# A change to a kernel

A Trainium2 kernel in raw Bass. Each change is traced through the code before it is run; then its result is given, and at the end why.

## The inputs

The reference program's inputs, by name, type and shape:

~~~text
L0_attn_query: float32 [1, 1024, 256]
L0_attn_kv_k: float32 [32, 128, 256]
L0_attn_kv_v: float32 [32, 128, 256]
L0_attn_Wq: float32 [256, 256]
L0_attn_Wo: float32 [256, 256]
L0_ffn_router_w: float32 [8, 256]
L0_ffn_w1: float32 [8, 256, 64]
L0_ffn_w2: float32 [8, 64, 256]
L0_ffn_w3: float32 [8, 256, 64]
L0_c: float32 [1, 256]
L0_wmod: float32 [256, 1536]
L1_attn_key: float32 [2, 256, 256]
L1_attn_value: float32 [2, 256, 256]
L1_attn_Wqkv: float32 [768, 256]
L1_attn_Wproj: float32 [256, 256]
L1_attn_bproj: float32 [256]
L1_ffn_ln1_w: float32 [256]
L1_ffn_ln2_w: float32 [256]
L1_ffn_wq: float32 [256, 2048]
L1_ffn_wk: float32 [256, 2048]
L1_ffn_wv: float32 [256, 2048]
L1_ffn_wo: float32 [2048, 256]
L1_ffn_gate_w: float32 [16, 256]
L1_ffn_eg_w: float32 [16, 176, 256]
L1_ffn_eu_w: float32 [16, 176, 256]
L1_ffn_ed_w: float32 [16, 256, 176]
L1_ffn_sg_w: float32 [352, 256]
L1_ffn_su_w: float32 [352, 256]
L1_ffn_sd_w: float32 [256, 352]
L1_c: float32 [1, 256]
L1_wmod: float32 [256, 1536]
~~~

## The kernel

This version passes the check below. Parts that the changes do not touch are left out, as marked.

~~~python
from contextlib import ExitStack
import numpy as np
import concourse.bass as bass
from concourse import mybir
F32 = mybir.dt.float32
BF16 = mybir.dt.bfloat16
F32R = mybir.dt.float32r
ALU = mybir.AluOpType
ACT = mybir.ActivationFunctionType
AX = mybir.AxisListType
P = 128
T = 1024
# ... lines 13 to 33 left out
    def sb(self, name, shape, dt=F32):
        return self.ctx.enter_context(self.nc.sbuf_tensor(f"{self.tag}_{name}", shape, dt))
    def sem(self, name):
        self.sems.append(self.nc.alloc_semaphore(name=f"{self.tag}_{name}"))
        return self.sems[-1]
# ... lines 39 to 49 left out
class Merge:
    PARTS = ((0, 8, 0), (8, DIRECT[0], 1))
    PIECES = ((0, 8), (8, 12), (12, DIRECT[0]))
    STEPS = 20
    PAIRS = 12
    def __init__(self, room, psum, ident, o_dram, den_dram, o_stored, o_full, o_out, s1_free, chunks, o, w_dram, gate, x, bias_dram=None):
        self.psum, self.ident, self.o_dram, self.den_dram, self.w_dram = psum, ident, o_dram, den_dram, w_dram
        self.o_stored, self.o_full, self.o_out, self.s1_free, self.chunks = o_stored, o_full, o_out, s1_free, chunks
        self.o, self.gate, self.x, self.bias_dram = o, gate, x, bias_dram
        sb, sem = room.sb, room.sem
# ... lines 60 to 73 left out
        self.w_clear, self.w_loaded, self.w_gated, self.sel_ready = sem("w_clear"), sem("w_loaded"), sem("w_gated"), sem("sel_ready")
# ... lines 75 to 77 left out
    def rows(self, n):
        lo, hi, c = self.PARTS[n]
        return slice(0, HD * (hi - lo))
    def den_rows(self, n):
        lo, hi, c = self.PARTS[n]
        return slice(0, 8 * (hi - lo))
    def place(self, lo, hi):
        n = 0 if lo < self.PARTS[0][1] else 1
        first = self.PARTS[n][0]
# ... lines 87 to 90 left out
        for lo, hi in self.PIECES + ((DIRECT[0], H),):
# ... lines 92 to 95 left out
    def store(self, sp, u):
        h, half = u // 2, u % 2
        lo, hi = next(piece for piece in self.PIECES if piece[0] <= h < piece[1])
# ... lines 99 to 104 left out
    def store_reciprocals(self, sp, n):
        lo, hi, c = self.PARTS[n]
# ... lines 107 to 112 left out
        for lo, hi in self.PIECES:
# ... lines 114 to 116 left out
    def load_den(self, sp, lo, hi):
# ... lines 118 to 120 left out
        by_row = self.piece_dram(lo, hi).rearrange("(g r) h (c n) -> r (h c) g n", r=32, n=P)
# ... lines 122 to 128 left out
    def add_den(self, pool, n):
        rows = self.den_rows(n)
        pool.wait_ge(self.den_loaded[n], 16 * (1 + n))
        for g in (1, 2, 3):
            if g > 1:
                pool.wait_ge(self.den_steps[n], g - 1)
            first = self.den4[rows, n, 0, :] if g == 1 else self.den[rows, n, :]
            pool.tensor_tensor(self.den[rows, n, :], first, self.den4[rows, n, g, :], ALU.add).then_inc(self.den_steps[n], 1)
        pool.wait_ge(self.den_steps[n], 3)
    def add_sums(self, pool, n, strips):
        rows, c = self.rows(n), self.PARTS[n][2]
        pool.wait_ge(self.sums_loaded[n], 64 * (1 + n))
        for g in strips:
            if g > 1:
                pool.wait_ge(self.sum_steps[n], g - 1)
            first = self.o4[rows, c, 0, :] if g == 1 else self.o[rows, c, :]
# ... lines 145 to 168 left out
    def select(self, dve):
        by_strip = self.ident[:, :].rearrange("p (g r) -> p r g", r=32)
        for n in range(2):
            dve.tensor_reduce(self.w_direct[:, n, D:D + 1], by_strip[:, HD:HD + 1, :], AX.X, ALU.add).then_inc(self.sel_ready, 1)
# ... lines 173 to 180 left out
    def add_out(self, dve, k):
        bank = k % 4
# ... lines 183 to 185 left out
        if self.is_pair(k):
            i = k - self.PAIRS
            dve.wait_ge(self.out_free, 8 + 2 * i + 2 if i < 2 else 2 * i + 2)
            dve.tensor_tensor(self.x[:, 2 * i:2 * i + 2, :], self.x[:, 2 * i:2 * i + 2, :],
                              self.psum[:, bank, :].rearrange("p (a n) -> p a n", n=D), ALU.add).then_inc(self.out_free, 1)
            return
        t = self.tile_of(k)
        dve.reciprocal(self.rec_token[:, k:k + 1], self.psum[:, bank, D:D + 1]).then_inc(self.token_ready, 1)
# ... lines 194 to 196 left out
        dve.scalar_tensor_tensor(self.x[:, t, :], self.psum[:, bank, 0:D], self.rec_token[:, k:k + 1], self.x[:, t, :],
                                 ALU.mult, ALU.add).then_inc(self.out_free, 1)
    def product(self, pe, k):
        bank = k % 4
        if k == 0:
            pe.wait_ge(self.s1_free, self.chunks)
            pe.wait_ge(self.w_gated, 2)
            pe.wait_ge(self.sel_ready, 2)
        if k >= 4:
            pe.wait_ge(self.out_free, k - 3)
        if self.is_pair(k):
            i = k - self.PAIRS
            if i == 0:
                for ready in self.o_ready:
                    pe.wait_ge(ready, 1)
            deep = self.rows(1)
            for a in range(2):
                token, out = slice((2 * i + a) * P, (2 * i + a + 1) * P), self.psum[:, bank, a * D:(a + 1) * D]
                pe.matmul(out, self.o[:, 0, token], self.w[:, 0, :], start=(a == 0), stop=False)
                mm = pe.matmul(out, self.o[deep, 1, token], self.w[deep, 1, :], start=False, stop=(a == 1))
            mm.then_inc(self.out_full, 1)
            return
        t, n = self.tile_of(k), int(k >= 8)
        pe.wait_ge(self.o_full, 2 * DIRECT[n] + t // 4 + 1)
        pe.matmul(self.psum[:, bank, 0:D + 1], self.o_out[:, 2 * n + t // 4, (t % 4) * P:(t % 4 + 1) * P], self.w_direct[:, n, :],
                  start=True, stop=True).then_inc(self.out_full, 1)
class Attention:
    def __init__(self, nc, ctx, psum, ident, ident_bf, tag, nkt, nb, o_dram, k_dram=None, v_dram=None, v_sb=None):
        self.nc, self.psum, self.ident, self.ident_bf, self.nkt, self.nb = nc, psum, ident, ident_bf, nkt, nb
# ... lines 226 to 239 left out
        sb, sem = room.sb, room.sem
# ... lines 241 to 243 left out
        self.k_rows = sb("k_rows", [P, nb, self.per_strip], F32R)
        self.q_rows = sb("q_rows", [P, nb, T], F32R)
# ... lines 246 to 249 left out
        self.zeros = sb("zeros", [P, nkt * HD], F32)
        self.one = sb("one", [P, 1], F32)
# ... lines 252 to 256 left out
        self.k_set = sem("k_set")
        self.k_loaded = sem("k_loaded")
        self.k_high = sem("k_high")
        self.k_split = sem("k_split")
        self.q_loaded = [sem(f"q_loaded{b}") for b in range(nb)]
        self.v_loaded = sem("v_loaded")
        self.v_ready = sem("v_ready")
        self.zeros_ready = sem("zeros_ready")
        self.table_loaded = sem("table_loaded")
# ... lines 266 to 273 left out
        self.q_set = sem("q_set")
# ... lines 275 to 299 left out
    def load_k(self, sp, h):
        keys = self.k_dram[HD * h:HD * h + HD, :]
        for n in range(2):
            part = keys[:, n * self.per_strip:(n + 1) * self.per_strip]
            at = STRIP * n
            for row in range(0, MROW, HD):
                sp.dma_start(self.k_in[at + row:at + row + HD, :], part).then_inc(self.k_loaded, 16)
    def load_v(self, sp, h):
        sp.dma_start(self.v_in[:, :], self.v_dram[h, :, :]).then_inc(self.v_loaded, 16)
    def split_keys(self, pool, h):
        b = h % self.nb
        pool.wait_ge(self.k_loaded, 96 * (h + 1))
        pool.tensor_tensor(self.k_rows[:, b, :], self.k_in[:, :], self.zeros[:, 0:1].broadcast_to([P, self.per_strip]),
                           ALU.add).then_inc(self.k_high, 1)
# ... lines 314 to 319 left out
    def copy_v(self, pool, h):
        b = h % self.nb
        if self.v_sb is None:
# ... lines 323 to 326 left out
        if h >= self.nb:
# ... lines 328 to 335 stand in the diff
        pool.memset(self.v_ext[:, :, :, HD:HD + 1], 1.0).then_inc(self.v_const, 1)
    def first_keys(self, pool):
        pool.memset(self.k_in[:, :], 1.0).then_inc(self.k_set, 1)
# ... lines 339 to 353 stand in the diff
        raw = self.v_sb is None
        first_heads = min(nb, 3)
        in_slots = sum(len(self.steps_after(u, g)) for u in range(us) for g in range(groups))
        def heads_split(u):
            return min(H, self.early + u + 1, nb + u // 2)
# ... lines 359 to 369 stand in the diff
            got = first_heads
            if raw:
# ... lines 372 to 378 left out
            sent = self.early + 1 if raw else H
            for u in range(2 * DIRECT[0]):
                sp.wait_ge(self.o_full, u + 1)
                merge.store(sp, u)
# ... lines 383 to 389 stand in the diff
                    self.load_k(sp, sent)
# ... lines 391 to 412 left out
            if front is not None:
                sp.wait_ge(front.extra_loaded, 16)
        @block.gpsimd
        def _(pool):
            def split_max(u):
# ... lines 418 to 425 left out
                pool.tensor_tensor(bf[:, :, :, MROW], neg, zero, ALU.add).then_inc(self.max_steps, 1)
# ... lines 427 to 429 left out
                pool.tensor_tensor(bf[:, :, :, MROW + 1], rest, zero, ALU.add).then_inc(self.max_steps, 1)
# ... lines 431 to 433 left out
            pool.wait_ge(self.zeros_ready, 1)
# ... lines 435 to 443 left out
            else:
                split_max(0)
                pool.wait_ge(projection.v_taken, TT)
# ... lines 447 to 476 left out
        def _(pe):
            def first_wait(n):
# ... lines 479 to 481 left out
                if c == 0 and u % 2 == 0:
                    h = u // 2
                    pe.wait_ge(self.q_loaded[h % nb], 16 * q_loads * (h // nb + 1))
# ... lines 485 to 504 left out
            def turn_maxima(u):
                b, half, bank = (u // 2) % nb, u % 2, self.bank_of(self.turn_at)
# ... lines 507 to 536 left out
            def slot(u, g):
                j = group * g
                one = u * steps + 2 * g + ahead
# ... lines 540 to 542 left out
                if one < self.chunks:
                    first_wait(one)
                    first_half(one, 1)
                    first_half(one, 0).then_inc(self.s1_full, 1)
# ... lines 547 to 557 left out
                for k in steps_here[:1]:
                    merge.product(pe, k)
# ... lines 560 to 563 left out
                elif u > 0:
                    pv_group(u - 1, groups - 1)
# ... lines 566 to 577 stand in the diff
            if front is not None:
                front.banks_free(pe)
# ... lines 580 to 584 left out
            for k in range(in_slots, merge.STEPS):
                merge.product(pe, k)
        @block.vector
        def _(dve):
# ... lines 589 to 605 left out
            dve.tensor_copy(self.ident_r[:, :], self.ident[:, :]).then_inc(self.turn_const, 1)
# ... lines 607 to 629 left out
        def _(act):
            def put_row(u):
# ... lines 632 to 646 stand in the diff
            act.wait_ge(self.table_loaded, 1)
            put_row(0)
            for u in range(us):
                for j in range(nkt):
# ... lines 651 to 656 left out
                    act.activation(self.probs[:, p % self.pring, :], psum[:, self.bank_of(self.filling(j)), :],
                                   ACT.Exp).then_inc(self.exp_done, 1)
LN_EPS = 1e-5
RMS_EPS = 1e-6
class Front:
# ... lines 662 to 665 left out
    def __init__(self, room, psum, space, ident, ident_bf, mod_col, mod_row, gates, x, h_t, wq):
        self.psum, self.ident, self.ident_bf, self.mod_col, self.mod_row, self.gates = psum, ident, ident_bf, mod_col, mod_row, gates
        self.x, self.h_t, self.wq = x, h_t, wq
        space = space[:, :, :, :].rearrange("p c g t -> p (c g t)")
        self.wmod = space[:, 0:24 * D].rearrange("p (l c n) -> p l c n", l=2, c=DC)
        self.xn = space[:, 24 * D:(24 + TT) * D].rearrange("p (t n) -> p t n", n=D)
        sb, sem = room.sb, room.sem
        self.c = sb("c", [P, 2 * DC])
        self.c_exp = sb("c_exp", [P, 2 * DC])
# ... lines 675 to 680 stand in the diff
        self.var = sb("var", [P, TT])
        self.rstd = sb("rstd", [P, TT])
# ... lines 683 to 685 left out
        self.w_loaded = [sem(f"w_loaded{i}") for i in range(3)]
        self.exp_ready, self.silu_steps, self.ones_ready, self.wide_ready = (sem(n) for n in ("exp_ready", "silu_steps", "ones_ready", "wide_ready"))
# ... lines 688 to 695 left out
    def register(self, block, attention, c_dram, wmod_dram, ident_dram, x_dram, extra_dram, extra, wq_dram):
        first = 2 * D
        @block.sync
        def _(sp):
# ... lines 700 to 713 stand in the diff
        @block.gpsimd
        def _(pool):
# ... lines 716 to 727 stand in the diff
                    pe.wait_ge(self.even_ready, t // 2 + 1)
                else:
                    pe.wait_ge(self.odd_ready, t // 2 + 1)
                for c in range(DC):
                    mm = pe.transpose(self.psum[:, 2 * c + t // 4, (t % 4) * P:(t % 4 + 1) * P],
                                      self.xn[:, t, c * P:(c + 1) * P], self.ident[:, :])
# ... lines 734 to 737 left out
        def _(dve):
            done = [0]
            def step(ins, n=1):
# ... lines 741 to 746 stand in the diff
            dve.wait_ge(self.silu_steps, 1)
            dve.reciprocal(self.c_exp[:, :], self.c_exp[:, :]).then_inc(self.silu_steps, 1)
# ... lines 749 to 760 left out
            dve.tensor_scalar(self.var[:, :], self.mv[:, :, 1], LN_EPS, None, ALU.add).then_inc(self.var_ready, 1)
            dve.wait_ge(self.cols_full, 1)
            dve.tensor_copy(self.mod_col[:, 0:2], self.psum[:, self.COL_BANK, 0:2]).then_inc(self.cols_taken, 1)
            dve.tensor_scalar(self.mod_col[:, 2:4], self.psum[:, self.COL_BANK, 2:4], 1.0, None, ALU.add).then_inc(self.cols_taken, 1)
# ... lines 765 to 771 left out
        @block.scalar
        def _(act):
# ... lines 774 to 780 stand in the diff
                act.activation(self.c_wide[:, i, :], self.ones[:, :], ACT.Identity, scale=self.c_silu[:, i:i + 1]).then_inc(self.wide_ready, 1)
            act.wait_ge(self.id_loaded, 16)
            act.activation(self.ident_bf[:, :], self.ident[:, :], ACT.Copy).then_inc(self.id_cast, 1)
# ... lines 784 to 811 left out
    def later_products(self, pe, n):
# ... lines 813 to 818 left out
        layer = (self.COLS if kind == "col" else self.ROWS)[i][0]
        pe.wait_ge(self.w_loaded[1 + layer], 16)
# ... lines 821 to 826 stand in the diff
        act.wait_ge(self.later_full, 1)
# ... lines 828 to 835 left out
    def make_gates(self, pool, spare):
# ... lines 837 to 841 left out
        pool.tensor_scalar(spare[:, :], spare[:, :], -1.0, None, ALU.add).then_inc(self.gate_steps, 1)
# ... lines 843 to 849 left out
def load_all(eng, loads, loaded):
    for dst, src in loads:
# ... lines 852 to 860 stand in the diff
    with ExitStack() as ctx:
# ... lines 862 to 873 left out
        block = r.block()
# ... lines 875 to 878 left out
        def _(dve):
# ... lines 880 to 884 left out
            def statistics(src, rms, eps, nth):
# ... lines 886 to 897 left out
                dve.tensor_scalar(var[:, :], v, eps, None, ALU.add).then_inc(var_ready, 1)
# ... lines 899 to 906 left out
            if two:
# ... lines 908 to 912 left out
                for t in range(TT):
                    dve.wait_ge(steps, done[0] - TT + t + 1)
                    dve.scalar_tensor_tensor(h_nat[:, t, :], xs[:, t, :], rstd[:, t:t + 1], bias_row, ALU.mult,
                                             ALU.add).then_inc(steps, 1)
# ... lines 917 to 940 left out
        def _(act):
# ... lines 942 to 944 left out
            for i in range(2):
                act.wait_ge(turned, 4 * i + 4)
                for c in range(DC):
                    act.activation(h_t[:, c, i * 512:(i + 1) * 512], psum[:, 2 * c + i, :], ACT.Identity,
                                   scale=scale_col[:, c:c + 1],
                                   bias=bias_col[:, c:c + 1] if bias_col is not None else 0.0).then_inc(taken, 1)
            act.wait_ge(taken, 4)
class Projection:
    def __init__(self, room, psum, h_t, w, names, highs, lows, v_sb=None):
        self.psum, self.h_t, self.w, self.names, self.highs, self.lows, self.v_sb = psum, h_t, w, names, highs, lows, v_sb
        sem = room.sem
        self.full, self.high_done, self.low_done = sem("full"), sem("high_done"), sem("low_done")
        self.v_full, self.v_taken = (sem("v_full"), sem("v_taken")) if v_sb is not None else (None, None)
        self.pieces = [(i, c, half) for c in range(DC) for i in range(len(highs)) for half in range(2)]
# ... lines 959 to 964 stand in the diff
                pe.wait_ge(self.low_done, n - 3)
            if front is not None:
                front.tokens_ready(pe, half)
# ... lines 968 to 971 left out
    def value_products(self, pe, t):
        if t >= 4:
            pe.wait_ge(self.v_taken, t - 3)
        else:
            pe.wait_ge(self.low_done, len(self.pieces) - 3 + t)
        for k in range(DC):
            mm = pe.matmul(self.psum[:, 4 + t % 4, 0:D], self.h_t[:, k, t * P:(t + 1) * P], self.w[:, k, self.names - 1, :],
                           start=(k == 0), stop=(k == DC - 1))
        mm.then_inc(self.v_full, 1)
    def banks_free(self, pe):
        if self.v_sb is not None:
# ... lines 983 to 991 stand in the diff
    def values(self, act):
        for t in range(self.tiles):
# ... lines 994 to 996 left out
    def low_parts(self, dve):
        for n, (i, c, half) in enumerate(self.pieces):
            cut = slice(half * 512, (half + 1) * 512)
            dve.wait_ge(self.high_done, n + 1)
            dve.scalar_tensor_tensor(self.lows[i][:, c, cut], self.psum[:, 4 + n % 4, :], 0.25 if i == 0 else 1.0, self.highs[i][:, c, cut],
                                     ALU.mult, ALU.subtract).then_inc(self.low_done, 1)
def route(nc, psum, tag, h_t, w, ident, ident_bf, n_exp, top, n_rows, cw_dram=None, cw_sb=None):
    with ExitStack() as ctx:
# ... lines 1005 to 1014 left out
        block = r.block()
# ... lines 1016 to 1035 left out
        def _(act):
            act.wait_ge(less_ready, 1)
            act.activation(e[:, :, :], s[:, :, :], ACT.Exp).then_inc(exp_ready, 1)
# ... lines 1039 to 1072 left out
def experts_low(nc, psum, h_bf, w_in, w2_in, cw_t, ident, ident_bf, gate, x):
    ff, hid = 64, 512
    mt = hid // P
    with ExitStack() as ctx:
# ... lines 1077 to 1088 left out
        add = r.sb("add", [P, 2, 2 * D])
# ... lines 1090 to 1093 left out
        block = r.block()
# ... lines 1095 to 1181 left out
def add_gated(dve, psum, bank, y_full, add, add_done, gate, x, x_done):
    for i in range(TT // 2):
# ... lines 1184 to 1190 left out
        dve.tensor_tensor(x[:, 2 * i:2 * i + 2, :], x[:, 2 * i:2 * i + 2, :],
                          add[:, i % 2, :].rearrange("p (a n) -> p a n", n=D), ALU.add).then_inc(x_done, 1)
    dve.wait_ge(x_done, TT // 2)
FH, FD = 16, 128
EXPERTS, TOP, HIDDEN = 16, 6, 176
# ... lines 1196 to 1198 left out
PARTS = [(0, 0), (0, 1), (1, 0)]
FF_SCALE = 1.0 / float(np.sqrt(np.float32(FD)))
def wide_attention(nc, psum, t_t, qk_in, wv_in, wo_in, qk_dram, wv_dram, wo_dram, mask_dram, ident, x2):
# ... lines 1202 to 1206 left out
    slots = TT
# ... lines 1208 to 1210 left out
    with ExitStack() as ctx:
# ... lines 1212 to 1216 left out
        q_t = r.sb("q_t", [P, 2, 2, T], F32R)
        k_t = r.sb("k_t", [P, 2, 2, T], F32R)
        v = r.sb("v", [P, 2, TT, 2, FD], F32R)
        probs = r.sb("probs", [P, 2, T])
# ... lines 1221 to 1235 stand in the diff
        turned, pt_hi, pt_lo = r.sem("turned"), r.sem("pt_hi"), r.sem("pt_lo")
        av_full, ao_hi, ao_lo = r.sem("av_full"), r.sem("ao_hi"), r.sem("ao_lo")
        rec_done, wo_full, wo_taken = r.sem("rec_done"), r.sem("wo_full"), r.sem("wo_taken")
        block = r.block()
        def bank_pair(i):
            return psum[:, 2 * (i % 2):2 * (i % 2) + 2, :].rearrange("p a n -> p (a n)")
        def walk(eng, slot):
            many = 4 * slots
# ... lines 1244 to 1277 left out
        def _(sp):
            sp.dma_start(mask[:, :], mask_dram).then_inc(mask_loaded, 16)
            def load(dst, src, loaded):
                sp.dma_start(dst[:, :], src).then_inc(loaded, 16)
# ... lines 1282 to 1296 left out
        def _(pool):
            def split(it, n, each, parts, par, src, size, loaded, hi, lo, used=None):
                if n >= 1:
                    pool.wait_ge(loaded, it * (16 * each) + 16 * n)
                if used:
                    pool.wait_ge(*used)
                pool.tensor_tensor(parts[:, par, 0, :], src[:, :], zero[:, :].broadcast_to([P, size]), ALU.add).then_inc(hi, 1)
                pool.wait_ge(hi, it * each + (n + 1))
                pool.tensor_tensor(parts[:, par, 1, :], src[:, :], parts[:, par, 0, :], ALU.subtract).then_inc(lo, 1)
# ... lines 1306 to 1328 left out
        def _(pe):
            def product(out, left, right, first, last):
                for n, (a, b) in enumerate(PARTS):
                    mm = pe.matmul(out, left(a), right(b), start=(first and n == 0), stop=(last and n == len(PARTS) - 1))
                return mm
            def project(it, count, what, h, part, bank=6):
# ... lines 1335 to 1344 left out
                if what == "v":
                    for n in range(2):
                        t = 2 * part + n
                        for k in range(DC):
                            mm = product(psum[:, bank, n * 2 * FD:(n + 1) * 2 * FD], lambda a: t_parts[:, a, k, t * P:(t + 1) * P],
                                         lambda b: wv[:, 0, b, k * 2 * FD:(k + 1) * 2 * FD], k == 0, k == DC - 1)
                mm.then_inc(proj_full, 1)
            def scores(it, h, i):
                par, n = h % 2, (i + 1) * P
                if 8 * h + i >= 2:
                    pe.wait_ge(exp_done, it * (2 * slots) + (slots * h + i - 1))
                if i == 0 or i == 4:
                    pe.wait_ge(proj_lo, it * pieces + max(pieces_to("q", h, i // 4), pieces_to("k", h, i // 4)))
# ... lines 1358 to 1365 stand in the diff
                    if h > 0 or i > 4 * part:
                        pe.wait_ge(pt_lo, it * (2 * turned_head) + (turned_to(h, i - 1, part) if i > 4 * part else turned_to(h - 1, slots - 1, part)))
                    for j in range(4 * part, min(4 * part + 4, i + 1)):
                        mm = pe.transpose(psum[:, 4 + part, (j % 4) * P:(j % 4 + 1) * P],
                                          probs[:, i % 2, j * P:(j + 1) * P], ident[:, :])
                    mm.then_inc(turned, 1)
            def times_v(it, h, half):
                par = h % 2
                if h > 0 or half > 0:
                    pe.wait_ge(wo_taken, it * (2 * slots) + (slots * h + 4 * half))
# ... lines 1376 to 1378 left out
                for j in range(n):
                    lo = max(0, (j - 4 * half) * P)
                    mm = product(psum[:, 7, lo:512], lambda a: v[:, a, j, par, :], lambda b: p_t[half][:, b, j, lo:512], j == 0, j == n - 1)
                mm.then_inc(av_full, 1)
            def times_wo(it, h, pair):
                par = h % 2
                if pair % 2 == 0:
                    pe.wait_ge(ao_lo, it * 4 + (2 * h + pair // 2 + 1))
                else:
                    pe.wait_ge(wo_taken, it * (2 * slots) + (slots * h + 2 * pair))
# ... lines 1389 to 1406 left out
            pe.wait_ge(t_lo, DC)
# ... lines 1408 to 1414 stand in the diff
                return v[:, part, 2 * at:2 * at + 2, :, :].rearrange("p t h n -> p (t h n)")
            return (q_t if what == "q" else k_t)[:, h % 2, part, at * 512:(at + 1) * 512]
        def turned_of(i, bank, part):
            return p_t[i // 4][:, part, 4 * bank:min(4 * bank + 4, i + 1), (i % 4) * P:(i % 4 + 1) * P]
        def turned_from(i, bank):
            n = min(4, i + 1 - 4 * bank)
            return psum[:, 4 + bank, 0:n * P].rearrange("p (j n) -> p j n", n=P)
        @block.scalar
        def _(act):
            def take_projection(it, count, what, h, at, bank=6):
# ... lines 1425 to 1427 left out
            def take_turned(it, h, i):
                for bank in range(turned_banks(i)):
                    act.wait_ge(turned, it * (2 * turned_head) + turned_to(h, i, bank))
                    act.activation(turned_of(i, bank, 0), turned_from(i, bank), ACT.Copy).then_inc(pt_hi, 1)
            def slot(it, p, n):
# ... lines 1433 to 1440 left out
                if tile:
                    h, i = tile
                    act.wait_ge(max_ready, it * (2 * slots) + (slots * h + i + 1))
# ... lines 1444 to 1453 left out
        def _(dve):
# ... lines 1455 to 1458 left out
            def add_wo(it, h, pair):
                par = h % 2
                dve.wait_ge(wo_full, it * slots + (4 * h + pair + 1))
                if pair % 2 == 0:
                    dve.wait_ge(rec_done, it * 4 + (2 * h + pair // 2 + 1))
                for n in range(2):
                    t = 2 * pair + n
                    dve.scalar_tensor_tensor(x2[:, t, :], psum[:, 7, n * D:(n + 1) * D], rec[:, par, t:t + 1],
                                             x2[:, t, :], ALU.mult, ALU.add).then_inc(wo_taken, 1)
            def invert(it, h, half):
                dve.wait_ge(exp_done, it * (2 * slots) + (slots * h + 4 * (half + 1)))
                cut = slice(4 * half, 4 * (half + 1))
                dve.reciprocal(rec[:, h % 2, cut], den[:, h % 2, cut]).then_inc(rec_done, 1)
            def take_turned(it, h, i):
                for bank in range(turned_banks(i)):
                    dve.wait_ge(pt_hi, it * (2 * turned_head) + turned_to(h, i, bank))
                    dve.tensor_tensor(turned_of(i, bank, 1), turned_from(i, bank), turned_of(i, bank, 0), ALU.subtract).then_inc(pt_lo, 1)
            def slot(it, p, n):
                tile, piece, past, use = tile_of(p - 1, n), piece_in(p - 1, n), tile_of(p - 3, n), bank7(p - 1, n)
# ... lines 1478 to 1483 stand in the diff
                    take_projection(it, *piece)
# ... lines 1485 to 1496 left out
                    dve.tensor_tensor(t_parts[:, 1, c, cut], t_t[:, c, cut], t_parts[:, 0, c, cut], ALU.subtract).then_inc(t_lo, 1)
# ... lines 1498 to 1505 stand in the diff
    n_pos = 2 * UT
# ... lines 1507 to 1509 left out
    with ExitStack() as ctx:
# ... lines 1511 to 1521 left out
        w_loaded = [r.sem(f"w_loaded{i}") for i in range(2)]
# ... lines 1523 to 1528 left out
        block = r.block()
# ... lines 1530 to 1538 left out
        def _(sp):
            for n in range(UT):
                par = n % 2
                if n >= 2:
                    sp.wait_ge(dn_lo, n - 1)
                if n >= 1:
                    sp.dma_start(gu_in[:, par, :], gu_dram[n]).then_inc(w_loaded[par], 16)
                    sp.dma_start(dn_in[:, par, :], down_dram[n]).then_inc(w_loaded[par], 16)
                if n >= 2:
                    sp.wait_ge(hid_done, 2 * n - 2)
                first = min(n * P // HIDDEN, EXPERTS + 1)
                cut = min((first + 1) * HIDDEN - n * P, P) if first < EXPERTS + 1 else P
                parts = [(0, cut, first), (cut, P, first + 1)] if cut < P else [(0, P // 2, first), (P // 2, P, first)]
                for lo, hi, e in parts:
                    sp.dma_start(cw[lo:hi, par, :], cw_dram[e:e + 1, :].broadcast_to([hi - lo, T])).then_inc(cw_loaded[par], 16)
# ... lines 1554 to 1559 left out
        def _(pe):
            def down(it, k):
                par, half = (k // 2) % 2, k % 2
# ... lines 1563 to 1570 left out
            def position(it, k):
                par, half = (k // 2) % 2, k % 2
# ... lines 1573 to 1600 left out
        def _(act):
            def split_gu(it, n):
                if n >= 1:
                    act.wait_ge(w_loaded[n % 2], it * 32 + 32 * ((n + 1) // 2))
# ... lines 1605 to 1634 left out
        def _(pool):
            def split(it, n):
                par = n % 2
                pool.wait_ge(gu_hi, it * 2 + (n + 1))
                pool.tensor_tensor(gu[:, par, 1, :], gu_in[:, par, :], gu[:, par, 0, :], ALU.subtract).then_inc(gu_lo, 1)
                pool.wait_ge(dn_hi, it * 2 + (n + 1))
                pool.tensor_tensor(dn[:, par, 1, :], dn_in[:, par, :], dn[:, par, 0, :], ALU.subtract).then_inc(dn_lo, 1)
# ... lines 1642 to 1647 left out
            pool.tensor_tensor(x[:, :, :], x[:, :, :], x2[:, :, :], ALU.add).then_inc(x2_added, 1)
        @block.vector
        def _(dve):
            def position(it, k):
                par, half = (k // 2) % 2, k % 2
                dve.wait_ge(silu_done, it * 4 + (k + 1))
                dve.tensor_tensor(prod[:, k % 2, :], silu[:, k % 2, :], psum[:, 2 * (k % 2) + 1, :], ALU.mult).then_inc(prod_done, 1)
                if half == 0:
                    dve.wait_ge(cw_loaded[par], it * 32 + 32 * (k // 4 + 1))
                dve.wait_ge(prod_done, it * 4 + (k + 1))
                dve.tensor_tensor(hid[:, k % 2, :], prod[:, k % 2, :], cw[:, par, half * 512:(half + 1) * 512], ALU.mult).then_inc(hid_done, 1)
# ... lines 1659 to 1667 left out
            for i in range(TT // 2):
# ... lines 1669 to 1673 left out
                dve.tensor_tensor(x[:, 2 * i:2 * i + 2, :], x[:, 2 * i:2 * i + 2, :], g, ALU.add).then_inc(x_done, 1)
def adaln_two_layers(nc, i, out):
    CLEARED.clear()
    with ExitStack() as ctx:
        def sb(name, shape, dt=F32):
            return ctx.enter_context(nc.sbuf_tensor(name, shape, dt))
        def scratch(name, shape, dt=F32):
            return nc.dram_tensor(name, shape, dt, kind="Internal").ap()
        psum = ctx.enter_context(nc.psum_tensor("psum", [P, 8, 512], F32))
        x = sb("x", [P, TT, D])
        h_t = sb("h_t", [P, DC, T])
        ident = sb("ident", [P, P])
        ident_bf = sb("ident_bf", [P, P], BF16)
# ... lines 1687 to 1698 left out
        with ExitStack() as part:
            with ExitStack() as core:
# ... lines 1701 to 1707 stand in the diff
                front = Front(attention.room, psum, merge.o4, ident, ident_bf, mod_col, mod_row, gates, x, h_t, wq[:, :, 0, :])
# ... lines 1709 to 1715 stand in the diff
            w_up = part.enter_context(nc.sbuf_tensor("w_up", [P, 2, DC, 512], F32))
            w_down = part.enter_context(nc.sbuf_tensor("w_down", [P, 4, D], F32))
            normalise(nc, psum, "n1", x, ident, False, mod_col[:, 6:8], mod_col[:, 4:6], h_t, h_bf,
                      loads=[(w_router[:, :, :], chunks(i["router0"])),
                             (w_up[:, 0, :, :], chunks(i["w1"])), (w_up[:, 1, :, :], chunks(i["w3"])),
                             (w_down[:, :, :], chunks(i["w2"]))], busy=ident_bf)
            cw_t = part.enter_context(nc.sbuf_tensor("cw_t0", [P, T], F32))
            route(nc, psum, "r0", h_t, w_router, ident, ident_bf, 8, 2, 8, cw_sb=cw_t)
            experts_low(nc, psum, h_bf, w_up, w_down, cw_t, ident, ident_bf, gates[:, 1, :], x)
        with ExitStack() as part:
            with ExitStack() as core:
                v_sb = core.enter_context(nc.sbuf_tensor("v_sb", [P, H, TT, HD], F32))
# ... lines 1728 to 1735 stand in the diff
                    wqkv = front.enter_context(nc.sbuf_tensor("wqkv", [P, DC, 3, D], F32))
                    normalise(nc, psum, "n2", x, ident, False, mod_col[:, 10:12], mod_col[:, 8:10], h_t,
                              loads=[(wqkv[:, :, :, :].rearrange("p c i n -> p c (i n)"), chunks(i["wqkv1"]))], busy=ident_bf)
# ... lines 1739 to 1745 stand in the diff
            wv_in = part.enter_context(nc.sbuf_tensor("wv_in", [P, 2 * DC * FD], F32))
            wo_in = part.enter_context(nc.sbuf_tensor("wo_in", [P, D], F32))
            normalise(nc, psum, "n3", x, ident, True, ln_w[:, 0:2], None, h_t, None, mod_row[:, 5, :], mod_row[:, 4, :], x2,
                      [(qk_in[:, :], i["wqk2"][0, :, :]), (wv_in[:, :], i["wv2"][0, :, :]), (wo_in[:, :], i["wo2"][0, :, :])], ident_bf)
            wide_attention(nc, psum, h_t, qk_in, wv_in, wo_in, i["wqk2"], i["wv2"], i["wo2"], i["mask"], ident, x2)
# ... lines 1751 to 1753 left out
            normalise(nc, psum, "n4", x2, ident, True, ln_w[:, 2:4], None, h_t,
                      loads=[(w_router[:, :, :], chunks(i["router1"])), (gu_in[:, 0, :], i["w_gu"][0]), (dn_in[:, 0, :], i["w_dn"][0])], busy=ident_bf)
# ... lines 1756 to 1803 left out
~~~

## The check

Each version is built for the chip and then run in the instruction-level simulator with its race detector on. The run must end, and the outputs must be finite and agree with the reference within bounds. A version can fail by a data race, a semaphore race, a deadlock, NaN or inf, wrong values, a read of memory that it has not written, or a refusal by the build. The simulator fills memory that was never written with NaN and refuses most reads of bytes that still belong to an earlier tile.

## Change 1, to the kernel above

~~~diff
--- before.py
+++ after.py
@@ -328,8 +328,9 @@
             pool.wait_ge(self.o_full, 2 * (h - self.nb + 1))
         z = self.zeros[:, :].rearrange("p (k d) -> p k d", d=HD)
         pool.tensor_tensor(self.v_ext[:, b, :, 0:HD], v, z, ALU.add).then_inc(self.v_ready, 1)
+    def clear_queries(self, pool):
+        pool.memset(self.q_rows[:, :, :].bitcast(F32), 0.0).then_inc(self.q_set, 1)
     def clear(self, pool):
-        pool.memset(self.q_rows[:, :, :].bitcast(F32), 0.0).then_inc(self.q_set, 1)
         pool.memset(self.max_bf[:, :, :, :, :], 0.0).then_inc(self.turn_const, 1)
         pool.memset(self.v_ext[:, :, :, :], 0.0).then_inc(self.v_const, 1)
         pool.wait_ge(self.v_const, 1)
@@ -339,15 +340,17 @@
         pool.wait_ge(self.k_set, 1)
         pool.memset(self.zeros[:, :], 0.0).then_inc(self.zeros_ready, 1)
         pool.wait_ge(self.zeros_ready, 1)
+        self.clear_queries(pool)
         self.clear(pool)
         self.split_keys(pool, 0)
     def prepare(self, block):
         @block.gpsimd
         def _(pool):
             pool.memset(self.zeros[:, :], 0.0).then_inc(self.zeros_ready, 1)
+            self.clear_queries(pool)
             pool.memset(self.k_rows[:, :, :].bitcast(F32), 1.0).then_inc(self.k_set, 1)
             self.clear(pool)
-    def run(self, block, load_q, q_loads, merge, projection, front=None):
+    def run(self, block, load_q, load_kr, q_loads, merge, projection, front=None):
         psum, nkt, nb, steps, groups, group, us = self.psum, self.nkt, self.nb, self.steps, self.groups, self.group, self.us
         q_rows, k_rows = self.q_rows, self.k_rows
         ahead = steps + self.shift
@@ -359,11 +362,15 @@
         @block.sync
         def _(sp):
             sp.wait_ge(self.q_set, 1)
-            if not raw:
-                sp.wait_ge(self.k_set, 1)
-            projection.chunk_done(sp, 0)
+            projection.queries_done(sp)
             for h in range(first_heads):
-                load_q(sp, (0,) if h == 0 else (0, 1), q_rows[:, h, :], k_rows[:, h, :], h, self.q_loaded[h])
+                strips = (0,) if h == 0 else (0, 1)
+                load_q(sp, strips, q_rows[:, h, :], h, self.q_loaded[h])
+                if not raw:
+                    if h == 0:
+                        sp.wait_ge(self.k_set, 1)
+                        projection.chunk_done(sp, 0)
+                    load_kr(sp, strips, k_rows[:, h, :], h, self.q_loaded[h])
                 if raw and h == 0:
                     sp.wait_ge(self.k_split, 2)
                     self.load_k(sp, 1)
@@ -383,7 +390,9 @@
                 if got < min(H, nb + (u + 1) // 2):
                     if got == 8:
                         projection.chunk_done(sp, 1)
-                    load_q(sp, (0, 1), q_rows[:, got % nb, :], k_rows[:, got % nb, :], got, self.q_loaded[got % nb])
+                    load_q(sp, (0, 1), q_rows[:, got % nb, :], got, self.q_loaded[got % nb])
+                    if not raw:
+                        load_kr(sp, (0, 1), k_rows[:, got % nb, :], got, self.q_loaded[got % nb])
                     got += 1
                 while sent < min(H, heads_split(u) + 1):
                     sp.wait_ge(self.k_split, 2 * sent)
@@ -566,12 +575,17 @@
                 for k in steps_here[1:]:
                     merge.product(pe, k)
             projection.products(pe, front)
+            if front is not None:
+                front.stay_busy(pe)
+            values_ahead = min(2, projection.tiles)
+            for t in range(values_ahead):
+                projection.value_products(pe, t)
             for n in range(ahead):
                 first_wait(n)
                 first_half(n, 0)
                 first_half(n, 1).then_inc(self.s1_full, 1)
-                if n < projection.tiles:
-                    projection.value_products(pe, n)
+                if n + values_ahead < projection.tiles:
+                    projection.value_products(pe, n + values_ahead)
                 if front is not None:
                     front.later_products(pe, n)
             projection.banks_free(pe)
@@ -632,15 +646,23 @@
                 act.wait_ge(self.turned, u + 1)
                 act.activation(self.q_max[0:QMAX_ROWS, u % 2, :], psum[0:QMAX_ROWS, self.bank_of(self.turn_at), :],
                                ACT.Copy).then_inc(self.row_ready, 1)
+            def load_table():
+                act.wait_ge(self.zeros_ready, 1)
+                act.activation(self.one[:, :], self.zeros[:, 0:1], ACT.Exp).then_inc(self.table_loaded, 1)
+            if not raw:
+                load_table()
+            projection.high_queries(act)
+            projection.queries_done(act)
             act.wait_ge(self.q_set, 1)
+            load_q(act, (1,), q_rows[:, 0, :], 0, self.q_loaded[0])
             if not raw:
+                projection.high_keys(act)
+                projection.chunk_done(act, 0)
                 act.wait_ge(self.k_set, 1)
-            act.wait_ge(self.zeros_ready, 1)
-            act.activation(self.one[:, :], self.zeros[:, 0:1], ACT.Exp).then_inc(self.table_loaded, 1)
-            projection.high_parts(act, 0)
-            projection.chunk_done(act, 0)
-            load_q(act, (1,), q_rows[:, 0, :], k_rows[:, 0, :], 0, self.q_loaded[0])
+                load_kr(act, (1,), k_rows[:, 0, :], 0, self.q_loaded[0])
             projection.high_parts(act, 1)
+            if raw:
+                load_table()
             projection.values(act)
             if front is not None:
                 front.take_later(act)
@@ -675,6 +697,7 @@
         self.c_silu = sb("c_silu", [P, 2 * DC])
         self.c_wide = sb("c_wide", [P, 2 * DC, P])
         self.ones = sb("ones", [P, P])
+        self.ones_bf = sb("ones_bf", [P, P], BF16)
         self.root = sb("root", [P, 1])
         self.stats = sb("stats", [P, TT, 6])
         self.mv = sb("mv", [P, TT, 2])
@@ -700,14 +723,15 @@
             by_row = [wmod_dram[n].rearrange("(c p) n -> p c n", p=P) for n in range(2)]
             x_tiles = x_dram.rearrange("(t p) d -> p t d", p=P)
             sp.dma_start(self.c[:, :], c_dram).then_inc(self.c_loaded, 16)
-            sp.dma_start(self.wmod[:, 0, :, 0:first], by_row[0][:, :, 0:first]).then_inc(self.w_loaded[0], 16)
             for n in range(2):
                 sp.dma_start(self.x[:, 4 * n:4 * n + 4, :], x_tiles[:, 4 * n:4 * n + 4, :]).then_inc(self.x_loaded[n], 16)
+            sp.dma_start(self.wmod[:, 0, :, 0:first], by_row[0][:, :, 0:first]).then_inc(self.w_loaded[0], 16)
             sp.dma_start(self.ident[:, :], ident_dram).then_inc(self.id_loaded, 16)
             sp.wait_ge(attention.k_set, 1)
             attention.load_k(sp, 0)
             sp.dma_start(self.wq, wq_dram).then_inc(self.wq_loaded, 16)
             attention.load_v(sp, 0)
+            sp.wait_ge(attention.k_loaded, 96)
             sp.dma_start(self.wmod[:, 0, :, first:6 * D], by_row[0][:, :, first:6 * D]).then_inc(self.w_loaded[1], 16)
             sp.dma_start(self.wmod[:, 1, :, :], by_row[1]).then_inc(self.w_loaded[2], 16)
             sp.dma_start(extra, extra_dram).then_inc(self.extra_loaded, 16)
@@ -716,12 +740,15 @@
             attention.first_keys(pool)
         @block.tensor
         def _(pe):
+            pe.wait_ge(self.ones_ready, 1)
+            keep_busy(pe, self.psum, self.ones_bf, 90)
             pe.wait_ge(self.silu_steps, 3)
             pe.wait_ge(self.w_loaded[0], 16)
             for i in range(2):
                 for c in range(DC):
                     mm = self.col_product(pe, i, c)
             mm.then_inc(self.cols_full, 1)
+            keep_busy(pe, self.psum, self.ones_bf, 20)
             pe.wait_ge(self.id_loaded, 16)
             for t in range(TT):
                 if t % 2 == 0:
@@ -741,6 +768,7 @@
                 done[0] += n
                 ins.then_inc(self.steps, 1)
                 dve.wait_ge(self.steps, done[0])
+            dve.memset(self.ones_bf[:, :], 1.0).then_inc(self.ones_ready, 1)
             dve.memset(self.ones[:, :], 1.0).then_inc(self.ones_ready, 1)
             dve.wait_ge(self.exp_ready, 1)
             dve.tensor_scalar(self.c_exp[:, :], self.c_exp[:, :], 1.0, None, ALU.add).then_inc(self.silu_steps, 1)
@@ -774,7 +802,7 @@
             act.wait_ge(self.c_loaded, 16)
             act.activation(self.c_exp[:, :], self.c[:, :], ACT.Exp, scale=-1.0).then_inc(self.exp_ready, 1)
             act.wait_ge(self.exp_ready, 1)
-            act.wait_ge(self.ones_ready, 1)
+            act.wait_ge(self.ones_ready, 2)
             act.activation(self.root[:, :], self.ones[:, 0:1], ACT.Sqrt).then_inc(self.root_table, 1)
             act.wait_ge(self.silu_steps, 3)
             for i in range(2 * DC):
@@ -821,6 +849,8 @@
         mm = self.col_product(pe, i, c) if kind == "col" else self.row_product(pe, i)
         if at == len(self.groups) - 1:
             mm.then_inc(self.later_full, 1)
+    def stay_busy(self, pe):
+        keep_busy(pe, self.psum, self.ones_bf, 25, 3)
     def banks_free(self, pe):
         pe.wait_ge(self.later_taken, 8)
     def take_later(self, act):
@@ -852,9 +882,9 @@
         eng.dma_start(dst, src).then_inc(loaded, 16)
     if loads:
         eng.wait_ge(loaded, 16 * len(loads))
-def keep_busy(pe, psum, ident_bf, n):
+def keep_busy(pe, psum, ident_bf, n, bank=7):
     for _ in range(n):
-        pe.matmul(psum[:, 7, 0:P], ident_bf[:, :], ident_bf[:, :], start=True, stop=True)
+        pe.matmul(psum[:, bank, 0:P], ident_bf[:, :], ident_bf[:, :], start=True, stop=True)
 def normalise(nc, psum, tag, x, ident, rms, scale_col, bias_col, h_t, h_bf=None, scale_row=None, bias_row=None,
               h_nat=None, loads=(), busy=None):
     two = scale_row is not None
@@ -959,6 +989,8 @@
         self.tiles = TT if v_sb is not None else 0
     def chunk_done(self, eng, c):
         eng.wait_ge(self.low_done, len(self.pieces) // DC * (c + 1))
+    def queries_done(self, eng):
+        eng.wait_ge(self.low_done, 2)
     def products(self, pe, front=None):
         for n, (i, c, half) in enumerate(self.pieces):
             if n >= 4:
@@ -983,9 +1015,13 @@
             pe.wait_ge(self.v_taken, TT)
         else:
             pe.wait_ge(self.low_done, len(self.pieces))
-    def high_parts(self, act, c):
+    def high_queries(self, act):
+        self.high_parts(act, 0, (0,))
+    def high_keys(self, act):
+        self.high_parts(act, 0, (1,))
+    def high_parts(self, act, c, which=(0, 1)):
         for n, (i, chunk, half) in enumerate(self.pieces):
-            if chunk == c:
+            if chunk == c and i in which:
                 act.wait_ge(self.full, n + 1)
                 act.activation(self.highs[i][:, c, half * 512:(half + 1) * 512], self.psum[:, 4 + n % 4, :], ACT.Copy,
                                scale=0.25 if i == 0 else 1.0).then_inc(self.high_done, 1)
@@ -1221,15 +1257,13 @@
         p_t = [r.sb(f"p_t{half}", [P, 2, 4 * (half + 1), 512], F32R) for half in range(2)]
         ao = r.sb("ao", [P, 2, 512], F32R)
         mask = r.sb("mask", [P, P])
-        mask_bf = r.sb("mask_bf", [P, P], BF16)
-        id_bf = r.sb("id_bf", [P, P], BF16)
         zero = r.sb("zero", [P, 1])
         neg_max = r.sb("neg_max", [P, TT])
         den = r.sb("den", [P, 2, TT])
         rec = r.sb("rec", [P, 2, TT])
         qk_loaded, wv_loaded, wo_loaded = r.sem("qk_loaded"), r.sem("wv_loaded"), r.sem("wo_loaded")
         zero_set, qk_hi, qk_lo, wv_hi, wv_lo, wo_hi, wo_lo = (r.sem(n) for n in ("zero_set", "qk_hi", "qk_lo", "wv_hi", "wv_lo", "wo_hi", "wo_lo"))
-        mask_loaded, const_ready = r.sem("mask_loaded"), r.sem("const_ready")
+        mask_loaded, masked = r.sem("mask_loaded"), r.sem("masked")
         t_hi, t_lo = r.sem("t_hi"), r.sem("t_lo")
         proj_full, proj_hi, proj_lo = r.sem("proj_full"), r.sem("proj_hi"), r.sem("proj_lo")
         sc_full, max_ready, exp_done = r.sem("sc_full"), r.sem("max_ready"), r.sem("exp_done")
@@ -1358,8 +1392,8 @@
                 s = bank_pair(i)
                 for lo in range(0, n, 512):
                     hi = min(lo + 512, n)
-                    product(s[:, lo:hi], lambda a: q_t[:, par, a, i * P:(i + 1) * P], lambda b: k_t[:, par, b, lo:hi], True, hi < n)
-                pe.matmul(s[:, i * P:n], id_bf[:, :], mask_bf[:, :], start=False, stop=True).then_inc(sc_full, 1)
+                    mm = product(s[:, lo:hi], lambda a: q_t[:, par, a, i * P:(i + 1) * P], lambda b: k_t[:, par, b, lo:hi], True, True)
+                mm.then_inc(sc_full, 1)
             def turn(it, h, i):
                 pe.wait_ge(exp_done, it * (2 * slots) + (slots * h + i + 1))
                 for part in range(turned_banks(i)):
@@ -1408,7 +1442,6 @@
             for n, what in enumerate("qk"):
                 project(0, n, what, 0, 0, 6 + n)
             pe.wait_ge(t_lo, 2 * DC)
-            pe.wait_ge(const_ready, 2)
             walk(pe, slot)
         def piece_of(what, h, at, part):
             if what == "v":
@@ -1478,6 +1511,9 @@
                 if tile:
                     h, i = tile
                     dve.wait_ge(sc_full, it * (2 * slots) + (slots * h + i + 1))
+                    last = bank_pair(i)[:, i * P:(i + 1) * P]
+                    dve.tensor_tensor(last, last, mask[:, :], ALU.add).then_inc(masked, 1)
+                    dve.wait_ge(masked, it * (2 * slots) + (slots * h + i + 1))
                     dve.tensor_reduce(neg_max[:, i:i + 1], bank_pair(i)[:, 0:(i + 1) * P], AX.X, ALU.max,
                                       negate=True).then_inc(max_ready, 1)
                 if piece:
@@ -1498,8 +1534,6 @@
             for n, what in enumerate("qk"):
                 take_projection(0, n, what, 0, 0, 6 + n)
             dve.wait_ge(mask_loaded, 16)
-            dve.tensor_copy(mask_bf[:, :], mask[:, :]).then_inc(const_ready, 1)
-            dve.tensor_copy(id_bf[:, :], ident[:, :]).then_inc(const_ready, 1)
             walk(dve, slot)
             dve.wait_ge(wo_taken, FH * slots)
 def experts_high(nc, psum, t_t, gu_in, dn_in, gu_dram, down_dram, cw_dram, ident, x2, gate, x, out_dram):
@@ -1701,7 +1735,7 @@
                 attention = Attention(nc, core, psum, ident, ident_bf, "a0", nk0 // P, 3, o0, i["k0"], i["v0"])
                 q_high = core.enter_context(nc.sbuf_tensor("q_high", [P, DC, T], F32R))
                 q_low = core.enter_context(nc.sbuf_tensor("q_low", [P, DC, T], F32R))
-                def load_q(eng, strips, q_rows, k_rows, h, loaded):
+                def load_q(eng, strips, q_rows, h, loaded):
                     send_rows(eng, strips, q_rows, (q_high, q_low, q_high), h, None, loaded)
                 merge = attention.merging(den0, h_t, i["wo0"], gates[:, 0, :], x)
                 wq = core.enter_context(nc.sbuf_tensor("wq", [P, DC, 1, D], F32))
@@ -1709,7 +1743,7 @@
                 projection = Projection(attention.room, psum, h_t, wq, 1, (q_high,), (q_low,))
                 with nc.Block() as block:
                     front.register(block, attention, i["c"], i["wmod"], i["ident"], i["x"], i["ln_w"], ln_w[:, :], chunks(i["wq0"]))
-                    attention.run(block, load_q, 6, merge, projection, front)
+                    attention.run(block, load_q, None, 6, merge, projection, front)
         with ExitStack() as part:
             h_bf = part.enter_context(nc.sbuf_tensor("h_bf", [P, DC, T], BF16))
             w_router = part.enter_context(nc.sbuf_tensor("w_router0", [P, DC, 8], F32))
@@ -1728,8 +1762,9 @@
                 attention = Attention(nc, core, psum, ident, ident_bf, "a1", T // P, 4, o1, v_sb=v_sb)
                 q_high, q_low, k_high, k_low = (core.enter_context(nc.sbuf_tensor(f"{n}1", [P, DC, T], F32R))
                                                 for n in ("q_high", "q_low", "k_high", "k_low"))
-                def load_q(eng, strips, q_rows, k_rows, h, loaded):
+                def load_q(eng, strips, q_rows, h, loaded):
                     send_rows(eng, strips, q_rows, (q_high, q_low, q_high), h, None, loaded)
+                def load_kr(eng, strips, k_rows, h, loaded):
                     send_rows(eng, strips, k_rows, (k_high, k_high, k_low), h, T // 2, loaded)
                 merge = attention.merging(den1, h_t, i["wproj1"], gates[:, 2, :], x, i["bproj"])
                 with ExitStack() as front:
@@ -1739,7 +1774,7 @@
                     projection = Projection(attention.room, psum, h_t, wqkv, 3, (q_high, k_high), (q_low, k_low), v_sb)
                     with nc.Block() as block:
                         attention.prepare(block)
-                        attention.run(block, load_q, 12, merge, projection)
+                        attention.run(block, load_q, load_kr, 12, merge, projection)
         with ExitStack() as part:
             x2 = part.enter_context(nc.sbuf_tensor("x2", [P, TT, D], F32))
             qk_in = part.enter_context(nc.sbuf_tensor("qk_in", [P, 2 * DC * FD], F32))
~~~

### Trace

1. The hunks, in order.
- `clear_queries` splits the `q_rows` memset (`q_set`) out of `clear`. `first_keys` and `prepare` call it.
- `run` gains `load_kr`. SP waits `queries_done` for queries, and `k_set` plus `chunk_done(0)` for keys; the steady loop is split likewise.
- PE gains `stay_busy` (bank 3) and two value tiles ahead of the first scores.
- ACT: `load_table` moves, `high_parts` splits into queries and keys, and head 0's strip 1 is sent in two calls.
- Front: new `ones_bf`, reordered loads, a wait on `k_loaded` 96, `keep_busy` of 90 and 20 on bank 7, and `ones_ready` 2 for ACT.
- `keep_busy` takes a bank; Projection gains helpers.
- Wide attention: the bf16 mask matmul goes, and DVE adds the mask in PSUM with new semaphore `masked`; `const_ready` goes.
- The callers of `load_q` and `run` change.

2. Can queries leave before they are written? With two `highs`, as in layer 1, `pieces` begins (0,0,0), (0,0,1), (1,0,0), (1,0,1), (0,1,0). Thus `low_done` 2 means both query halves of chunk 0 are in `q_low`. DVE reached that after `high_done` 2, so `q_high` is in as well. In layer 0 the pieces are (0,0,0), (0,0,1), (0,1,0), (0,1,1), and the old `chunk_done(0)` waited 4//2 = 2, the same number. Keys still wait 8//2 = 4. Head 8 waits `chunk_done(1)` = 8 before both loads. Closed by piece order.

3. Row buffers against the memsets. In `prepare`, `q_set` comes from the `q_rows` memset. SP and ACT both wait `q_set` 1 before `load_q`, and `k_set` 1 before the first `load_kr`. SP's heads 1 and 2 follow that wait in program order. In raw mode `load_kr` is None, and each call stands under `if not raw`, so None is never called.

4. Do the `q_loaded` counts still match? Layer 1 passes `q_loads` 12, so PE wants 192 for head 0. The old pair of `send_rows` calls over strips 0 and 1 is now the same two calls made separately: SP sends strip 0 of q and k, ACT strip 1 of q and k. The issued total is unchanged, and PE waits for the full total.

5. Could ACT's new order lock layer 1? ACT takes pieces 0 and 1, waits `low_done` 2, sends q, takes 2 and 3, waits 4, sends k, then takes 4 to 7. PE's piece 4 needs `low_done` 1 and piece 7 needs 4. DVE needs `high_done` n+1, which ACT raises in order 0 to 7. Pool raises `q_set` and `k_set` in `prepare` with no wait on any of these. No cycle. `load_table` reads `zeros` after `zeros_ready`, and it still precedes the wait on `table_loaded` in both modes.

6. Value tiles 0 and 1 moved ahead. Tile 0 writes bank 4 after `low_done` >= 8-3 = 5, and piece 4 was that bank's last user. Tile 1 writes bank 5 after 6. Tiles 2 and 3 wait 7 and 8. Tile 4, now at n=2, waits `v_taken` 1; tile 7, at n=5, waits 4. The printed ACT order runs `values` after `high_parts(act, 1)`, with no score wait printed between. The old loop emitted tiles 0 to 7 for n = 0 to 7, so for all TT to be issued `ahead` was at least 8; now n = 0 to 5 suffice. In layer 0 `tiles` is 0, so none is emitted.

7. `stay_busy` writes bank 3. Front's transposes use bank `2 * c + t // 4`, so bank 3 holds c=1, tokens 512 to 1023. Does somebody still read it? Every projection contracts over all DC chunks of `h_t`, and `products` calls `front.tokens_ready(pe, half)`. The half-1 wait must therefore cover that evacuation; its body is left out. The first scores follow on PE, where the Trainium skill (TensorE page) says matmuls start and complete in order. The operand `ones_bf` was waited for earlier on PE.

8. `keep_busy` in the front. DVE fills `ones_bf` first and raises `ones_ready` to 1, then `ones` to 2. PE waits 1 and ACT, which reads `ones`, waits 2. Each value has one meaning, since both increments come from one in-order queue. The 90 matmuls into bank 7 precede any printed consumer.

9. The 20 matmuls into bank 7 come after `cols_full`, while DVE may be reading `COL_BANK`. Is that bank 7? The constant is left out. It cannot well be 0 to 3; among 4 to 7 nothing printed decides. If it were 7, columns would be lost or a bank collision raised. This remains a residual risk, not a finding. Piece 3 writes bank 7 later, in PE order.

10. Front loads. `load_k` issues two strips times three rows, 6 DMAs, so 96, which is what `split_keys` expects for head 0. The SP wait comes after those issues, and they wait only `k_set`, raised by Pool's first memset. `wmod` first columns, `x` and `c` have their own semaphores, so the reordering changes no meaning.

11. Wide scores. For i=0, n=128: one product chunk in bank 0, `start=True`, `stop=True`. For i=5, n=768: chunks 0:512 and 512:768 in banks 2 and 3, each opening its own group. For i=7, two full banks. The last matmul carries `sc_full`, and in-order completion covers the first chunk.

12. The DVE add. `last` for i=5 is columns 640:768, inside the pair. It has one PSUM input, one SBUF input and an fp32 PSUM output; the PSUM page allows one PSUM tensor input and 4-byte writes. `mask` is complete by `mask_loaded` 16 before `walk`. The old matmul used the identity on the left, giving mask[row, col] unchanged, so the orientation agrees. An infinite mask would have made NaN through 0 times inf before, so the values are finite.

13. Ordering of the add. DVE waits `masked` at it*16 + 8h+i+1, one increment per tile: 1 first, 6 at h=0, i=5, 16 at h=1, i=7. The reduce then reads, and ACT waits `max_ready`. PE refills a pair only after `exp_done` of tile idx-2. Banks 2*(i%2) and +1 therefore have one engine at a time.

14. What went with `const_ready` 2? It also told PE that DVE had taken both first projections (banks 6 and 7). `scores` at i=0 waits `proj_lo` for both the q and k pieces, covering bank 7 before `times_v`. The guard of bank 6 inside `project` is in lines left out. Transposes use fp32 `ident`, loaded long before; no printed line still reads `id_bf` or `mask_bf`.

15. Space: `ones_bf` adds 256 bytes per partition, and wide attention gives back 512. Growth is small.

16. Weighing: every printed count closes. The riskiest new access is the in-place DVE add on the score bank, closed by `sc_full` before it, `masked` after it and `exp_done` before the refill. The unseen residuals are `COL_BANK` against bank 7 and `project`'s first guard on bank 6. The forecast is a pass.

Verdict before the run: it passes the check (chance of passing: 77 in 100).

### Result

The version passed the check. It also gave the right result on a Trainium2 chip.

## Why change 1 passed

A near version failed with a data race:

~~~text
PsumBankConflict: PSUM bank conflict (core 0): Activation READ(psum) and the earlier PE WRITE(psum) both use PSUM bank 7, partitions 0-31, and nothing orders them: the earlier instruction is PE instruction #167 and engine Activation is only synchronized with PE instructions through #142.
Prior Instruction I-1203 :  PE Matmult out=[dt.float32@psum_set+3584:[[4096, 128], [1, 128]]] in=[dt.bfloat16@a0_ones_bf_set:[[128, 128], [1, 128]], dt.bfloat16@a0_ones_bf_set:[[128, 128], [1, 128]]] start_tensor_calc=True stop_tensor_calc=True tile_size=(128, 128) tile_position=(0, 0) 
[cut]
~~~

From that version to this one:

~~~diff
--- before.py
+++ after.py
@@ -851,5 +851,5 @@
             mm.then_inc(self.later_full, 1)
     def stay_busy(self, pe):
-        keep_busy(pe, self.psum, self.ones_bf, 25)
+        keep_busy(pe, self.psum, self.ones_bf, 25, 3)
     def banks_free(self, pe):
         pe.wait_ge(self.later_taken, 8)
@@ -883,7 +883,7 @@
     if loads:
         eng.wait_ge(loaded, 16 * len(loads))
-def keep_busy(pe, psum, ident_bf, n):
+def keep_busy(pe, psum, ident_bf, n, bank=7):
     for _ in range(n):
-        pe.matmul(psum[:, 7, 0:P], ident_bf[:, :], ident_bf[:, :], start=True, stop=True)
+        pe.matmul(psum[:, bank, 0:P], ident_bf[:, :], ident_bf[:, :], start=True, stop=True)
 def normalise(nc, psum, tag, x, ident, rms, scale_col, bias_col, h_t, h_bf=None, scale_row=None, bias_row=None,
               h_nat=None, loads=(), busy=None):
~~~

The easiest place to break is `stay_busy`, issued directly after `projection.products(pe, front)`. In layer 0 the Projection's `highs` is `(q_high,)` alone, so `pieces` has four entries, and `self.psum[:, 4 + n % 4, :]` puts the last one, n = 3, in bank 7. ACT reads it after `act.wait_ge(self.full, n + 1)`, which covers PE only through that product. Nothing makes PE wait for this read before its filler matmuls.

The near version wrote the 25 fillers to bank 7. Its message pairs an Activation READ with a PE WRITE whose operands are `a0_ones_bf`: the write is #167, and ACT is synchronized through #142. The gap is exactly 25, so #142 is likely piece 3's last matmul.

Here `keep_busy(pe, self.psum, self.ones_bf, 25, 3)` uses bank 3, which no piece uses. Its earlier data are the transposes at `2 * c + t // 4` with c = 1 and t = 4 to 7. The products of half 1 come after `front.tokens_ready(pe, half)`, whose left-out body likely waits for their evacuation. Later score writes come from the same PE.

The message gives the rule that two engines' accesses to one bank and quadrant need an order. The Trainium skill's PSUM page says such a meeting raises a collision error on the chip. The near version on a chip: not run.

The trace in hindsight. The forecast was right. Step 7 decided it: it asked who still reads bank 3 and used `front.tokens_ready(pe, half)`, but rested on that left-out body. It did not observe that bank 7 would have met ACT's read of piece 3, and step 16 ranked another access as the riskiest. Steps 9 and 14 rested on left-out lines, `COL_BANK` and the first guard in `project`; step 9's view that the bank "cannot well be 0 to 3" was a guess. The pass shows that neither doubt led to a reported conflict in the simulator, and the outputs on the chip were right; the value of `COL_BANK` stays unprinted.

To carry over. When filler matmuls are added after a projection, list the PSUM banks that its last pieces leave for ACT to read, and check that the filler's bank is none of them and that its own earlier readers are already ordered before PE.
